# A change to a kernel

A Trainium2 kernel in Tile for eight cores. Each change is traced through the code before it is run; then its result is given, and at the end why.

## The inputs

From the reference program:

~~~python
kernel_name = 'mk_adaln_d1_jaxref_r8_dc369e'
~~~

The reference program's inputs, by name, type and shape, before any split over the cores:

~~~text
L0_attn_x: bfloat16 [16, 256, 128]
L0_attn_WQ_w: bfloat16 [128, 128]
L0_attn_WQ_b: bfloat16 [128]
L0_attn_WK_w: bfloat16 [128, 128]
L0_attn_WK_b: bfloat16 [128]
L0_attn_WV_w: bfloat16 [128, 128]
L0_attn_WV_b: bfloat16 [128]
L0_attn_Wo_w: bfloat16 [128, 128]
L0_attn_Wo_b: bfloat16 [128]
L0_ffn_router_w: bfloat16 [8, 128]
L0_ffn_w_fc: bfloat16 [8, 128, 512]
L0_ffn_b_fc: bfloat16 [8, 512]
L0_ffn_w_proj: bfloat16 [8, 512, 128]
L0_ffn_b_proj: bfloat16 [8, 128]
L0_c: bfloat16 [16, 128]
L0_wmod: bfloat16 [128, 768]
~~~

## The kernel

This version passes the check below. Lines that stand in the diff are not repeated here, as marked.

~~~python
import numpy as np
from concourse import mybir
F32 = mybir.dt.float32
BF = mybir.dt.bfloat16
U32 = mybir.dt.uint32
I32 = mybir.dt.int32
AF = mybir.ActivationFunctionType
ALU = mybir.AluOpType
CORES = ("core_a", "core_b", "hbm")
def input_shard_spec():
    return {"L0_attn_x": (CORES, None, None), "L0_c": (CORES, None)}
def _consts():
    import ml_dtypes
    rmt = np.zeros((128, 128), np.float32)
    for e in range(128):
        h, d = divmod(e, 8)
        if d < 4:
            rmt[e, h * 8 + d + 4] = 1.0
        else:
            rmt[e, h * 8 + d - 4] = -1.0
    freq = 1.0 / 10000.0 ** (2.0 * np.arange(4, dtype=np.float32) / 8)
    ang = np.arange(256, dtype=np.float32)[:, None] * freq[None, :].astype(np.float32)
    cos, sin = np.cos(ang), np.sin(ang)
    d = np.arange(128) % 4
    bfc = np.concatenate([np.eye(128, dtype=np.float32), rmt, cos.T[d], sin.T[d]], 1).astype(ml_dtypes.bfloat16)
    head_in_tile = (np.arange(128) % 32) // 8
    hm = (head_in_tile[:, None] == np.arange(4)[None, :]).astype(np.float32)
    iota8 = np.tile(np.arange(8, dtype=np.float32)[None, :], (128, 2))
    f = np.concatenate([hm, iota8], 1).astype(np.float32)
    return np.ascontiguousarray(bfc), np.ascontiguousarray(f)
def kernel(tc, ins, outs):
    nc = tc.nc
    cb_np, cf_np = _consts()
    cb_d = nc.inline_tensor(cb_np, name="constb")
    cf_d = nc.inline_tensor(cf_np, name="constf")
    SPLIT = (0, 1, 2)
    JOINT = (3, 4, 5, 6, 7)
    with (
        tc.sbuf_pool(name="c", bufs=1) as cp,
        tc.sbuf_pool(name="w", bufs=2) as wp,
# ... lines 41 to 277 stand in the diff
        acc = cp.tile([128, 4, 128], F32, name="acc")
        def mid(b, o):
            bs = slice(2 * b, 2 * b + 2)
            rc = wp.tile([128, 2, 16], F32, name="rc")
            nc.vector.reciprocal(rc[:], o[:, :, :, 8])
            on = wp.tile([128, 2, 16, 8], BF, name="on")
# ... lines 284 to 312 stand in the diff
            tg = wp.tile([128, 2], F32, name="tg")
            nc.scalar.activation(tg[:], df[:], AF.Tanh, scale=0.5)
# ... lines 315 to 352 stand in the diff
                    nc.tensor.matmul(py[:, i, :], lhsT=g[:, k, 128 * i : 128 * i + 128], rhs=wpj[:, e, k, :], start=(k == 0), stop=(k == 3))
            for i in range(nt):
                t = t0 + i
                nc.vector.scalar_tensor_tensor(
                    out=acc[:, t, :], in0=py[:, i, :], scalar=comb[:, t, e : e + 1], in1=acc[:, t, :], op0=ALU.mult, op1=ALU.add
                )
        pid = nc.sync.partition_id()
        ov = outs[0].rearrange("(r b) (p i) c -> b p r (i c)", r=8, i=2)
        def send(b):
            bs = slice(2 * b, 2 * b + 2)
            mine = cp.tile([128, 2, 128], BF, name=f"mine{b}")
            every = cp.tile([128, 8, 256], BF, name=f"every{b}")
            tmp = cp.tile([128, 2, 128], F32, name=f"tmp{b}")
            nc.vector.tensor_tensor(
                out=tmp[:], in0=acc[:, bs, :], in1=gbB[:, b, :].unsqueeze(1).broadcast_to([128, 2, 128]), op=ALU.mult
            )
            nc.vector.tensor_tensor(out=mine[:], in0=tmp[:], in1=x1[:, bs, :], op=ALU.add)
            with tc.collective(replica_groups=[list(range(8))], shared_outs=[every[:]], sems=1) as cc:
                (recv,) = cc.sems
                inc = cc.remote_dma_broadcast_einops(
                    every[:], mine[:].rearrange("p i c -> p (i c)"), remote_sem=recv, repeat="R p f -> S p R f"
                )
# ... lines 375 to 392 stand in the diff
~~~

## The check

Each version is built for the chip and then run in the instruction-level simulator with its race detector on. The run must end, and the outputs must be finite and agree with the reference within bounds. A version can fail by a data race, a semaphore race, a deadlock, NaN or inf, wrong values, a read of memory that it has not written, or a refusal by the build. The simulator fills memory that was never written with NaN and refuses most reads of bytes that still belong to an earlier tile. Tile gives a tile its slot at its first write; tiles of one tag take their slots in the order in which the code first writes them, while other ready work may be reordered; a deadlock over slots is found when the kernel is built.

## Change 1, to the kernel above

~~~diff
--- before.py
+++ after.py
@@ -41,237 +41,275 @@
         tc.psum_pool(name="pm", bufs=2) as pm,
         tc.psum_pool(name="pb", bufs=2) as pb,
         tc.psum_pool(name="po", bufs=2) as po,
+        tc.manual_schedule(),
     ):
+        tiny = cp.tile([128, 1], F32, name="tiny")
+        nc.vector.memset(tiny[:], 0.0)
+        tiny2 = cp.tile([128, 1], F32, name="tiny2")
+        nc.scalar.activation(tiny2[:], tiny[:], AF.Exp)
         x = cp.tile([128, 2, 2, 128], BF, name="x")
         xv = ins["L0_attn_x"].rearrange("b (p i) c -> p b (i c)", i=2)
         xd = x[:].rearrange("p b i c -> p b (i c)")
-        nc.sync.dma_start(out=xd[:, 0:1, :], in_=xv[:, 0:1, :])
         ct = cp.tile([2, 128], BF, name="ct")
-        nc.scalar.dma_start(out=ct[:], in_=ins["L0_c"][:, :])
         cbt = cp.tile([128, 768], BF, name="cbt")
-        nc.scalar.dma_start(out=cbt[:], in_=cb_d[:])
         wmod = cp.tile([128, 768], BF, name="wmod")
-        nc.sync.dma_start(out=wmod[:], in_=ins["L0_wmod"][:, :])
         wqk = cp.tile([128, 2, 128], BF, name="wqk")
-        nc.scalar.dma_start(out=wqk[:, 1, :], in_=ins["L0_attn_WK_w"][:, :])
-        nc.sync.dma_start(out=wqk[:, 0, :], in_=ins["L0_attn_WQ_w"][:, :])
-        bias4 = cp.tile([4, 128], BF, name="bias4")
-        for i, n in enumerate(("Q", "K", "V", "o")):
-            nc.gpsimd.dma_start(out=bias4[i : i + 1, :], in_=ins[f"L0_attn_W{n}_b"][:].unsqueeze(0))
+        bqk2 = cp.tile([2, 128], BF, name="bqk2")
+        bvo2 = cp.tile([2, 128], BF, name="bvo2")
         cft = cp.tile([128, 20], F32, name="cft")
-        nc.scalar.dma_start(out=cft[:], in_=cf_d[:])
         wv = cp.tile([128, 128], BF, name="wv")
-        nc.sync.dma_start(out=wv[:], in_=ins["L0_attn_WV_w"][:, :])
-        nc.sync.dma_start(out=xd[:, 1:2, :], in_=xv[:, 1:2, :])
         wo = cp.tile([128, 128], BF, name="wo")
-        nc.sync.dma_start(out=wo[:], in_=ins["L0_attn_Wo_w"][:, :])
         rw = cp.tile([8, 128], BF, name="rw")
-        nc.sync.dma_start(out=rw[:], in_=ins["L0_ffn_router_w"][:, :])
         bfr = cp.tile([32, 128], BF, name="bfr")
-        nc.sync.dma_start(out=bfr[:], in_=ins["L0_ffn_b_fc"].rearrange("e (k p) -> (e k) p", p=128))
         bpj = cp.tile([8, 128], BF, name="bpj")
-        nc.sync.dma_start(out=bpj[:], in_=ins["L0_ffn_b_proj"][:, :])
         wfc = cp.tile([128, 8, 512], BF, name="wfc")
         wpj = cp.tile([128, 8, 4, 128], BF, name="wpj")
+        nc.gpsimd.dma_start(out=wmod[:], in_=ins["L0_wmod"][:, :])
+        for i, n in enumerate(("Q", "K")):
+            nc.gpsimd.dma_start(out=bqk2[i : i + 1, :], in_=ins[f"L0_attn_W{n}_b"][:].unsqueeze(0))
+        nc.sync.dma_start(out=xd[:, 0:1, :], in_=xv[:, 0:1, :])
+        nc.sync.dma_start(out=ct[:], in_=ins["L0_c"][:, :])
+        nc.sync.dma_start(out=cbt[:], in_=cb_d[:])
+        nc.sync.dma_start(out=wqk[:, 1, :], in_=ins["L0_attn_WK_w"][:, :])
+        nc.sync.dma_start(out=wqk[:, 0, :], in_=ins["L0_attn_WQ_w"][:, :])
+        nc.sync.dma_start(out=xd[:, 1:2, :], in_=xv[:, 1:2, :])
+        nc.sync.dma_start(out=cft[:], in_=cf_d[:])
+        nc.sync.dma_start(out=wv[:], in_=ins["L0_attn_WV_w"][:, :])
+        nc.sync.dma_start(out=wo[:], in_=ins["L0_attn_Wo_w"][:, :])
+        nc.sync.dma_start(out=rw[:], in_=ins["L0_ffn_router_w"][:, :])
+        nc.sync.dma_start(out=bfr[:], in_=ins["L0_ffn_b_fc"].rearrange("e (k p) -> (e k) p", p=128))
+        nc.sync.dma_start(out=bpj[:], in_=ins["L0_ffn_b_proj"][:, :])
         for h in range(2):
             nc.sync.dma_start(out=wfc[:, 4 * h : 4 * h + 4, :], in_=ins["L0_ffn_w_fc"][4 * h : 4 * h + 4].rearrange("e c h -> c e h"))
             nc.sync.dma_start(
                 out=wpj[:, 4 * h : 4 * h + 4, :, :],
                 in_=ins["L0_ffn_w_proj"][4 * h : 4 * h + 4].rearrange("e (k p) c -> p e k c", p=128),
             )
-        ident = cbt[:, 0:128]
+        ident_late = cbt[:, 0:128]
         rmt = cbt[:, 128:256]
         cosT = cbt[:, 256:512]
         sinT = cbt[:, 512:768]
         hm = cft[:, 0:4]
-        iota8 = cft[:, 4:20].rearrange("p (i e) -> p i e", e=8)
-        tiny = cp.tile([128, 1], F32, name="tiny")
-        nc.vector.memset(tiny[:], 0.0)
-        tiny2 = cp.tile([128, 1], F32, name="tiny2")
-        nc.scalar.activation(tiny2[:], tiny[:], AF.Exp)
+        iota8 = cft[:, 4:12]
         ones = cp.tile([128, 128], BF, name="ones")
         nc.gpsimd.memset(ones[:], 1.0)
+        idt = cp.tile([128, 128], BF, name="idt")
+        nc.gpsimd.affine_select(
+            out=idt[:], in_=ones[:], pattern=[[1, 128]], base=0, channel_multiplier=-1, compare_op=ALU.is_equal, fill=0.0
+        )
+        ident = idt[:]
         zero = cp.tile([128, 288], BF, name="zero")
+        vaug = cp.tile([128, 4, 16, 9], BF, name="vaug")
         nc.gpsimd.memset(zero[:], 0.0)
-        vaug = cp.tile([128, 4, 16, 9], BF, name="vaug")
         nc.gpsimd.memset(vaug[:], 1.0)
+        for i, n in enumerate(("V", "o")):
+            nc.gpsimd.dma_start(out=bvo2[i : i + 1, :], in_=ins[f"L0_attn_W{n}_b"][:].unsqueeze(0))
         def layernorm(src, z):
             st = wp.tile([128, 2, 6], F32, name="st")
             mv = wp.tile([128, 2, 2], F32, name="mv")
             y = wp.tile([128, 2], F32, name="lny")
-            for i in range(2):
-                nc.vector.bn_stats(out=st[:, i, :], in_=src[:, i, :])
-            for i in range(2):
-                nc.vector.bn_aggr(out=mv[:, i, :], in_=st[:, i, :])
             v = wp.tile([128, 2], F32, name="lnv")
             t = wp.tile([128, 2], F32, name="lnt")
+            for i in range(2):
+                nc.vector.bn_stats(out=st[:, i, :], in_=src[:, i, :])
+            yield
+            for i in range(2):
+                nc.vector.bn_aggr(out=mv[:, i, :], in_=st[:, i, :])
             nc.vector.tensor_scalar(out=v[:], in0=mv[:, :, 1], scalar1=1e-5, scalar2=None, op0=ALU.add)
+            yield
             nc.vector.tensor_scalar(
-                out=t[:].bitcast(I32), in0=v[:].bitcast(I32), scalar1=1, scalar2=None, op0=ALU.logical_shift_right
-            )
-            nc.vector.tensor_scalar(
-                out=y[:].bitcast(I32), in0=t[:].bitcast(I32), scalar1=-1.0, scalar2=float(0x5F3759DF), op0=ALU.mult, op1=ALU.add
-            )
+                out=y[:].bitcast(I32), in0=v[:].bitcast(I32), scalar1=-0.5, scalar2=float(0x5F3759DF), op0=ALU.mult, op1=ALU.add
+            )
+            yield
             for _ in range(2):
                 nc.vector.tensor_tensor(out=t[:], in0=y[:], in1=y[:], op=ALU.mult)
+                yield
                 nc.vector.scalar_tensor_tensor(out=t[:], in0=t[:], scalar=-0.5, in1=v[:], op0=ALU.mult, op1=ALU.mult)
+                yield
                 nc.vector.scalar_tensor_tensor(out=y[:], in0=t[:], scalar=1.5, in1=y[:], op0=ALU.add, op1=ALU.mult)
+                yield
             for i in range(2):
                 nc.vector.tensor_scalar(
                     out=z[:, i, :], in0=src[:, i, :], scalar1=mv[:, i, 0:1], scalar2=y[:, i : i + 1], op0=ALU.subtract, op1=ALU.mult
                 )
+        def run(g, n=None):
+            k = 0
+            for _ in g:
+                k += 1
+                if k == n:
+                    return
         pt = pm.tile([128, 2], BF, name="pA", tag="A")
         nc.tensor.transpose(pt[:], ct[:], ident[0:2, 0:2])
         th = cp.tile([128, 2], F32, name="th")
-        cT = cp.tile([128, 2], F32, name="cT")
         nc.scalar.activation(th[:], pt[:], AF.Tanh, scale=0.5)
-        nc.vector.tensor_copy(cT[:], pt[:])
-        nc.vector.tensor_scalar(out=th[:], in0=th[:], scalar1=0.5, scalar2=0.5, op0=ALU.mult, op1=ALU.add)
+        z0 = wp.tile([128, 2, 128], BF, name="z")
+        z1 = wp.tile([128, 2, 128], BF, name="z")
+        ln0 = layernorm(x[:, 0], z0)
+        ln1 = layernorm(x[:, 1], z1)
+        run(ln0, 3)
         sil = cp.tile([128, 2], F32, name="sil")
-        nc.vector.tensor_tensor(out=sil[:], in0=th[:], in1=cT[:], op=ALU.mult)
         sp = cp.tile([128, 3, 2], BF, name="sp")
+        nc.vector.scalar_tensor_tensor(out=sil[:], in0=th[:], scalar=1.0, in1=pt[:], op0=ALU.add, op1=ALU.mult)
+        run(ln0, 1)
         nc.vector.tensor_copy(sp[:, 0, :], sil[:])
+        run(ln0, 1)
         nc.vector.tensor_tensor(out=sil[:], in0=sil[:], in1=sp[:, 0, :], op=ALU.subtract)
+        run(ln0, 1)
         nc.vector.tensor_copy(sp[:, 1, :], sil[:])
+        run(ln0, 1)
         nc.vector.tensor_tensor(out=sp[:, 2, :], in0=sil[:], in1=sp[:, 1, :], op=ALU.subtract)
-        pmod = pm.tile([128, 6, 2], F32, name="pA", tag="A")
-        for j in range(6):
-            for t in range(3):
-                nc.tensor.matmul(
-                    pmod[:, j, :], lhsT=wmod[:, j * 128 : (j + 1) * 128], rhs=sp[:, t, :], start=(t == 0), stop=(t == 2)
-                )
+        run(ln0)
         mod = cp.tile([128, 6, 2], F32, name="mod")
-        nc.vector.tensor_copy(mod[:], pmod[:])
         mod1 = cp.tile([128, 2, 2], F32, name="mod1")
-        nc.vector.tensor_scalar(
-            out=mod1[:], in0=mod[:].rearrange("p (a b) t -> p a b t", b=3)[:, :, 1, :], scalar1=1.0, scalar2=None, op0=ALU.add
-        )
         pqk = pm.tile([128, 2, 256], F32, name="pA", tag="A")
+        wqkT = cp.tile([128, 2, 256], BF, name="wqkT")
         for w in (1, 0):
             nc.tensor.matmul(pqk[:, w, :], lhsT=wqk[:, w, :], rhs=cbt[:, 0:256], start=True, stop=True)
-        wqkT = cp.tile([128, 2, 256], BF, name="wqkT")
         for w in (1, 0):
             nc.scalar.copy(wqkT[:, w, :], pqk[:, w, :])
-        pbc = pm.tile([128, 4], BF, name="pA", tag="A")
-        nc.tensor.transpose(pbc[:], bias4[:], ident[0:4, 0:4])
+        def modmm(js):
+            p = pm.tile([128, len(js), 2], F32, name="pA", tag="A")
+            for n, j in enumerate(js):
+                for t in range(3):
+                    nc.tensor.matmul(p[:, n, :], lhsT=wmod[:, j * 128 : (j + 1) * 128], rhs=sp[:, t, :], start=(t == 0), stop=(t == 2))
+            return p
+        pmod = modmm((0, 1))
+        nc.vector.tensor_scalar(out=mod[:, 0:2, :], in0=pmod[:], scalar1=0.5, scalar2=None, op0=ALU.mult)
+        nc.vector.tensor_scalar(out=mod1[:, 0, :], in0=mod[:, 1, :], scalar1=1.0, scalar2=None, op0=ALU.add)
         bcol = cp.tile([128, 4], BF, name="bcol")
-        nc.scalar.copy(bcol[:], pbc[:])
-        pbr = pm.tile([128, 4], F32, name="pA", tag="A")
-        nc.tensor.matmul(pbr[:, 0:2], lhsT=ident, rhs=bcol[:, 0:2], start=True, stop=True)
-        nc.tensor.matmul(pbr[:, 2:4], lhsT=rmt, rhs=bcol[:, 0:2], start=True, stop=True)
         bqk = cp.tile([128, 4], F32, name="bqk")
-        nc.scalar.copy(bqk[:], pbr[:])
         hT = cp.tile([128, 2, 256], BF, name="hT")
         qm = cp.tile([128, 2, 4, 256], BF, name="qm")
         kT = cp.tile([128, 2, 256], BF, name="kT")
         wvT = cp.tile([128, 128], BF, name="wvT")
-        def transpose_mod(z, dst, b, m):
-            p = pm.tile([128, 2, 128], BF, name="pA", tag="A")
-            for i in range(2):
-                nc.tensor.transpose(p[:, i, :], z[:, i, :], ident)
-            nc.vector.tensor_scalar(
-                out=dst, in0=p[:], scalar1=mod1[:, m, b : b + 1], scalar2=mod[:, 3 * m, b : b + 1], op0=ALU.mult, op1=ALU.add
-            )
-        def pre(b):
-            z = wp.tile([128, 2, 128], BF, name="z")
-            layernorm(x[:, b], z)
-            transpose_mod(z, hT[:, b, :].rearrange("c (p i) -> c i p", i=2), b, 0)
-            rhs = hT[:, b, :]
-            for w in (1, 0):
-                p = pm.tile([128, 2, 256], F32, name="pA", tag="A")
-                for r in range(2):
-                    nc.tensor.matmul(p[:, r, :], lhsT=wqkT[:, w, 128 * r : 128 * r + 128], rhs=rhs, start=True, stop=True)
-                t1 = wp.tile([128, 256], BF, name="t1")
-                t2 = wp.tile([128, 256], BF, name="t2")
-                nc.vector.scalar_tensor_tensor(out=t1[:], in0=p[:, 0, :], scalar=bqk[:, w : w + 1], in1=cosT, op0=ALU.add, op1=ALU.mult)
-                nc.vector.scalar_tensor_tensor(
-                    out=t2[:], in0=p[:, 1, :], scalar=bqk[:, 2 + w : 3 + w], in1=sinT, op0=ALU.add, op1=ALU.mult
-                )
-                if w == 1:
-                    nc.vector.tensor_tensor(out=kT[:, b, :], in0=t1[:], in1=t2[:], op=ALU.add)
-                else:
-                    t3 = wp.tile([128, 256], BF, name="t3")
-                    nc.vector.tensor_tensor(out=t3[:], in0=t1[:], in1=t2[:], op=ALU.add)
-                    for i in range(4):
-                        nc.vector.tensor_scalar(out=qm[:, b, i, :], in0=t3[:], scalar1=hm[:, i : i + 1], scalar2=None, op0=ALU.mult)
-            if b == 0:
-                pwv = pm.tile([128, 128], BF, name="pA", tag="A")
-                nc.tensor.transpose(pwv[:], wv[:], ident)
-                nc.scalar.copy(wvT[:], pwv[:])
-            pv = pm.tile([128, 2, 128], F32, name="pA", tag="A")
-            for i in range(2):
-                nc.tensor.matmul(pv[:, i, :], lhsT=hT[:, b, 128 * i : 128 * i + 128], rhs=wvT[:], start=True, stop=True)
-            nc.vector.tensor_copy(vaug[:, 2 * b : 2 * b + 2, :, 0:8], pv[:].rearrange("p i (h d) -> p i h d", d=8))
-        SC = 1.0 / np.sqrt(8.0).item()
-        def attn(b):
-            o = po.tile([128, 2, 16, 9], F32, name="o", tag="O")
-            nc.tensor.matmul(o[:].rearrange("p i h d -> p (i h d)"), lhsT=ones[:], rhs=zero[:], start=True, stop=False, skip_group_check=True)
-            for i in range(4):
-                for jp in range(2):
-                    s = pb.tile([128, 2, 512], F32, name="s", tag="S")
-                    for jj in range(2):
-                        j = 2 * jp + jj
-                        rows = slice(32 * j, 32 * j + 32)
-                        so = s[:, jj, 0:384].rearrange("p (g q) -> p g q", q=128)
-                        nc.tensor.matmul(
-                            so[:, 0:3:2, :], lhsT=kT[rows, b, 0:128], rhs=qm[rows, b, i, :].rearrange("p (g q) -> p g q", q=128),
-                            start=True, stop=False,
-                        )
-                    for jj in range(2):
-                        j = 2 * jp + jj
-                        rows = slice(32 * j, 32 * j + 32)
-                        nc.tensor.matmul(s[:, jj, 128:256], lhsT=kT[rows, b, 128:256], rhs=qm[rows, b, i, 128:256], start=False, stop=True)
-                    pT = wp.tile([128, 2, 3, 128], BF, name="pT", bufs=4)
-                    nc.scalar.activation(pT[:], s[:, :, 0:384].rearrange("p j (g q) -> p j g q", q=128), AF.Exp, scale=SC)
-                    nc.gpsimd.affine_select(
-                        out=pT[:, :, 0:2, :], in_=pT[:, :, 0:2, :], pattern=[[0, 2], [0, 2], [1, 128]], base=0, channel_multiplier=-1,
-                        compare_op=ALU.is_ge, fill=0.0,
-                    )
-                    for jj in range(2):
-                        h = 4 * (2 * jp + jj) + i
-                        nc.tensor.matmul(o[:, 1, h, :], lhsT=pT[:, jj, 2, :], rhs=vaug[:, 2 * b, h, :], start=False, stop=False, skip_group_check=True)
-                        nc.tensor.matmul(o[:, 0, h, :], lhsT=pT[:, jj, 0, :], rhs=vaug[:, 2 * b, h, :], start=False, stop=False, skip_group_check=True)
-                        nc.tensor.matmul(o[:, 1, h, :], lhsT=pT[:, jj, 1, :], rhs=vaug[:, 2 * b + 1, h, :], start=False, stop=True, skip_group_check=True)
-            return o
+        pz = pm.tile([128, 2, 128], BF, name="pA", tag="A")
+        for i in range(2):
+            nc.tensor.transpose(pz[:, i, :], z0[:, i, :], ident)
+        hv = hT[:, 0, :].rearrange("c (p i) -> c i p", i=2)
+        nc.scalar.activation(hv[:, 0, :], pz[:, 0, :], AF.Identity, scale=mod1[:, 0, 0:1], bias=mod[:, 0, 0:1])
+        nc.vector.tensor_scalar(out=hv[:, 1, :], in0=pz[:, 1, :], scalar1=mod1[:, 0, 0:1], scalar2=mod[:, 0, 0:1], op0=ALU.mult, op1=ALU.add)
+        pbc = pm.tile([128, 4], BF, name="pA", tag="A")
+        nc.tensor.transpose(pbc[:, 0:2], bqk2[:], ident[0:2, 0:2])
+        nc.scalar.copy(bcol[:, 0:2], pbc[:, 0:2])
+        pk = pm.tile([128, 2, 256], F32, name="pA", tag="A")
+        for r in range(2):
+            nc.tensor.matmul(pk[:, r, :], lhsT=wqkT[:, 1, 128 * r : 128 * r + 128], rhs=hT[:, 0, :], start=True, stop=True)
+        pbr = po.tile([128, 4], F32, name="pO", tag="O")
+        nc.tensor.matmul(pbr[:, 0:2], lhsT=ident, rhs=bcol[:, 0:2], start=True, stop=True)
+        nc.tensor.matmul(pbr[:, 2:4], lhsT=rmt, rhs=bcol[:, 0:2], start=True, stop=True)
+        nc.scalar.copy(bqk[:], pbr[:])
+        pq = pm.tile([128, 2, 256], F32, name="pA", tag="A")
+        for r in range(2):
+            nc.tensor.matmul(pq[:, r, :], lhsT=wqkT[:, 0, 128 * r : 128 * r + 128], rhs=hT[:, 0, :], start=True, stop=True)
+        run(ln1, 2)
+        t1 = wp.tile([128, 256], BF, name="t1")
+        t2 = wp.tile([128, 256], BF, name="t2")
+        nc.vector.scalar_tensor_tensor(out=t1[:], in0=pk[:, 0, :], scalar=bqk[:, 1:2], in1=cosT, op0=ALU.add, op1=ALU.mult)
+        nc.vector.scalar_tensor_tensor(out=t2[:], in0=pk[:, 1, :], scalar=bqk[:, 3:4], in1=sinT, op0=ALU.add, op1=ALU.mult)
+        nc.gpsimd.tensor_tensor(out=kT[:, 0, :], in0=t1[:], in1=t2[:], op=ALU.add)
+        q2 = wp.tile([128, 2, 256], BF, name="q2")
+        for r in range(2):
+            nc.scalar.activation(q2[:, r, :], pq[:, r, :], AF.Identity, bias=bqk[:, 2 * r : 2 * r + 1])
+        t1 = wp.tile([128, 256], BF, name="t1")
+        t2 = wp.tile([128, 256], BF, name="t2")
+        t3 = wp.tile([128, 256], BF, name="t3")
+        nc.vector.tensor_tensor(out=t1[:], in0=q2[:, 0, :], in1=cosT, op=ALU.mult)
+        nc.vector.tensor_tensor(out=t2[:], in0=q2[:, 1, :], in1=sinT, op=ALU.mult)
+        nc.vector.tensor_tensor(out=t3[:], in0=t1[:], in1=t2[:], op=ALU.add)
+        for i in range(4):
+            nc.vector.tensor_scalar(out=qm[:, 0, i, :], in0=t3[:], scalar1=hm[:, i : i + 1], scalar2=None, op0=ALU.mult)
+        pwv = pm.tile([128, 128], BF, name="pA", tag="A")
+        nc.tensor.transpose(pwv[:], wv[:], ident)
+        nc.scalar.copy(wvT[:], pwv[:])
+        pv = pm.tile([128, 2, 128], F32, name="pA", tag="A")
+        for i in range(2):
+            nc.tensor.matmul(pv[:, i, :], lhsT=hT[:, 0, 128 * i : 128 * i + 128], rhs=wvT[:], start=True, stop=True)
+        nc.scalar.copy(vaug[:, 0:2, :, 0:8], pv[:].rearrange("p i (h d) -> p i h d", d=8))
         gab = cp.tile([128, 2, 2], F32, name="gab")
         woT = cp.tile([128, 2, 128], BF, name="woT")
         xb = cp.tile([128, 2, 2, 128], F32, name="xb")
         gbB = cp.tile([128, 2, 128], F32, name="gbB")
         rwT = cp.tile([128, 8], BF, name="rwT")
         bfc = cp.tile([128, 32], F32, name="bfc")
+        def pre1():
+            b = 1
+            run(ln1)
+            p = pm.tile([128, 2, 128], BF, name="pA", tag="A")
+            yield
+            for i in range(2):
+                nc.tensor.transpose(p[:, i, :], z1[:, i, :], ident)
+            nc.vector.tensor_scalar(
+                out=hT[:, b, :].rearrange("c (p i) -> c i p", i=2), in0=p[:], scalar1=mod1[:, 0, b : b + 1], scalar2=mod[:, 0, b : b + 1],
+                op0=ALU.mult, op1=ALU.add,
+            )
+            yield
+            ps = {}
+            for w in (1, 0):
+                ps[w] = pm.tile([128, 2, 256], F32, name="pA", tag="A")
+                for r in range(2):
+                    nc.tensor.matmul(ps[w][:, r, :], lhsT=wqkT[:, w, 128 * r : 128 * r + 128], rhs=hT[:, b, :], start=True, stop=True)
+                t1 = wp.tile([128, 256], BF, name="t1")
+                t2 = wp.tile([128, 256], BF, name="t2")
+                nc.vector.scalar_tensor_tensor(out=t1[:], in0=ps[w][:, 0, :], scalar=bqk[:, w : w + 1], in1=cosT, op0=ALU.add, op1=ALU.mult)
+                nc.vector.scalar_tensor_tensor(
+                    out=t2[:], in0=ps[w][:, 1, :], scalar=bqk[:, 2 + w : 3 + w], in1=sinT, op0=ALU.add, op1=ALU.mult
+                )
+                if w == 1:
+                    nc.vector.tensor_tensor(out=kT[:, b, :], in0=t1[:], in1=t2[:], op=ALU.add)
+                    yield
+                else:
+                    t3 = wp.tile([128, 256], BF, name="t3")
+                    nc.vector.tensor_tensor(out=t3[:], in0=t1[:], in1=t2[:], op=ALU.add)
+                    for i in range(4):
+                        nc.vector.tensor_scalar(out=qm[:, b, i, :], in0=t3[:], scalar1=hm[:, i : i + 1], scalar2=None, op0=ALU.mult)
+                        if i == 0:
+                            yield
+            pv = pm.tile([128, 2, 128], F32, name="pA", tag="A")
+            for i in range(2):
+                nc.tensor.matmul(pv[:, i, :], lhsT=hT[:, b, 128 * i : 128 * i + 128], rhs=wvT[:], start=True, stop=True)
+            nc.vector.tensor_copy(vaug[:, 2:4, :, 0:8], pv[:].rearrange("p i (h d) -> p i h d", d=8))
         def prep2():
+            p = modmm((2, 3, 4, 5))
+            nc.vector.tensor_scalar(out=mod[:, 2:6, :], in0=p[:], scalar1=0.5, scalar2=None, op0=ALU.mult)
+            nc.vector.tensor_scalar(out=mod1[:, 1, :], in0=mod[:, 4, :], scalar1=1.0, scalar2=None, op0=ALU.add)
             gsg = cp.tile([128, 2, 2], F32, name="gsg")
             graw = mod[:].rearrange("p (a b) t -> p a b t", b=3)[:, :, 2, :]
             nc.vector.tensor_scalar(out=gsg[:], in0=graw, scalar1=0.0, scalar2=2.0, op0=ALU.is_ge, op1=ALU.mult)
             nc.vector.tensor_scalar(out=gsg[:], in0=gsg[:], scalar1=-1.0, scalar2=None, op0=ALU.add)
             nc.vector.tensor_tensor(out=gab[:], in0=graw, in1=gsg[:], op=ALU.mult)
             nc.vector.scalar_tensor_tensor(out=gab[:], in0=gab[:], scalar=0.25, in1=gsg[:], op0=ALU.max, op1=ALU.mult)
+            p = pm.tile([128, 42], BF, name="pA", tag="A")
+            nc.tensor.transpose(p[:, 0:8], rw[:], ident[0:8, 0:8])
+            nc.tensor.transpose(p[:, 8:40], bfr[:], ident[0:32, 0:32])
+            nc.tensor.transpose(p[:, 40:42], bvo2[:], ident[0:2, 0:2])
+            nc.vector.tensor_copy(rwT[:], p[:, 0:8])
+            nc.vector.tensor_copy(bfc[:], p[:, 8:40])
+            nc.vector.tensor_copy(bcol[:, 2:4], p[:, 40:42])
+            yield
             for b in range(2):
                 wog = wp.tile([128, 128], BF, name="wog")
+                dg = wp.tile([128, 2, 128], BF, name="dg")
+                ac = wp.tile([128, 1], F32, name="ac")
                 nc.vector.tensor_scalar(out=wog[:], in0=wo[:], scalar1=gab[:, 0, b : b + 1], scalar2=None, op0=ALU.mult)
                 p = pm.tile([128, 128], BF, name="pA", tag="A")
                 nc.tensor.transpose(p[:], wog[:], ident)
                 nc.vector.tensor_copy(woT[:, b, :], p[:])
+                nc.vector.tensor_scalar(out=dg[:, 1, :], in0=ident, scalar1=gab[:, 1, b : b + 1], scalar2=None, op0=ALU.mult)
+                yield
                 pr = pm.tile([128, 1], F32, name="pA", tag="A")
                 nc.tensor.matmul(pr[:], lhsT=woT[:, b, :], rhs=bcol[:, 2:3], start=True, stop=True)
-                ac = wp.tile([128, 1], F32, name="ac")
                 nc.vector.scalar_tensor_tensor(
                     out=ac[:], in0=bcol[:, 3:4], scalar=gab[:, 0, b : b + 1], in1=pr[:], op0=ALU.mult, op1=ALU.add
                 )
-                dg = wp.tile([128, 2, 128], BF, name="dg")
                 nc.vector.tensor_scalar(out=dg[:, 0, :], in0=ident, scalar1=ac[:], scalar2=None, op0=ALU.mult)
-                nc.vector.tensor_scalar(out=dg[:, 1, :], in0=ident, scalar1=gab[:, 1, b : b + 1], scalar2=None, op0=ALU.mult)
+                yield
                 pg = pm.tile([128, 2, 128], F32, name="pA", tag="A")
                 nc.tensor.matmul(pg[:], lhsT=ones[:], rhs=dg[:], start=True, stop=True)
                 nc.vector.tensor_tensor(
                     out=xb[:, b], in0=pg[:, 0, :].unsqueeze(1).broadcast_to([128, 2, 128]), in1=x[:, b], op=ALU.add
                 )
                 nc.vector.tensor_copy(gbB[:, b, :], pg[:, 1, :])
-            prw = pm.tile([128, 40], BF, name="pA", tag="A")
-            nc.tensor.transpose(prw[:, 0:8], rw[:], ident[0:8, 0:8])
-            nc.tensor.transpose(prw[:, 8:40], bfr[:], ident[0:32, 0:32])
-            nc.vector.tensor_copy(rwT[:], prw[:, 0:8])
-            nc.vector.tensor_copy(bfc[:], prw[:, 8:40])
+                yield
         x1 = cp.tile([128, 4, 128], F32, name="x1")
         h2T = cp.tile([128, 4, 128], BF, name="h2T")
         comb = cp.tile([128, 4, 8], F32, name="comb")
@@ -284,29 +322,45 @@
             nc.vector.tensor_tensor(
                 out=on[:], in0=o[:, :, :, 0:8], in1=rc[:].unsqueeze(3).broadcast_to([128, 2, 16, 8]), op=ALU.mult,
             )
+            yield
             p = pm.tile([128, 2, 128], BF, name="pA", tag="A")
             for i in range(2):
                 nc.tensor.transpose(p[:, i, :], on[:, i].rearrange("p h d -> p (h d)"), ident)
             oT = wp.tile([128, 256], BF, name="oT")
             nc.vector.tensor_copy(oT[:].rearrange("p (i q) -> p i q", i=2), p[:])
+            yield
             py = pm.tile([128, 2, 128], F32, name="pA", tag="A")
             for i in range(2):
                 nc.tensor.matmul(py[:, i, :], lhsT=oT[:, i:256:2], rhs=woT[:, b, :], start=True, stop=True)
             x1b = x1[:, bs, :]
             nc.vector.tensor_tensor(out=x1b, in0=py[:], in1=xb[:, b], op=ALU.add)
             z = wp.tile([128, 2, 128], BF, name="z")
-            layernorm(x1b, z)
-            transpose_mod(z, h2T[:, bs, :], b, 1)
+            ln = layernorm(x1b, z)
+            run(ln, 3)
+            yield
+            run(ln, 3)
+            yield
+            run(ln, 3)
+            yield
+            run(ln)
+            yield
+            p = pm.tile([128, 2, 128], BF, name="pA", tag="A")
+            for i in range(2):
+                nc.tensor.transpose(p[:, i, :], z[:, i, :], ident)
+            nc.vector.tensor_scalar(
+                out=h2T[:, bs, :], in0=p[:], scalar1=mod1[:, 1, b : b + 1], scalar2=mod[:, 3, b : b + 1], op0=ALU.mult, op1=ALU.add
+            )
+            yield
             pl = pm.tile([128, 2, 8], F32, name="pA", tag="A")
             for i in range(2):
                 nc.tensor.matmul(pl[:, i, :], lhsT=h2T[:, 2 * b + i, :], rhs=rwT[:], start=True, stop=True)
-            lg = wp.tile([128, 2, 8], F32, name="lg")
-            nc.vector.tensor_copy(lg[:], pl[:])
             m8 = wp.tile([128, 2, 8], F32, name="m8")
             ix = wp.tile([128, 2, 8], U32, name="ix")
             ixf = wp.tile([128, 2, 8], F32, name="ixf")
             gg = wp.tile([128, 2, 2], F32, name="gg")
             df = wp.tile([128, 2], F32, name="df")
+            lg = wp.tile([128, 2, 8], F32, name="lg")
+            nc.vector.tensor_copy(lg[:], pl[:])
             for i in range(2):
                 nc.vector.max(m8[:, i, :], lg[:, i, :])
             nc.vector.tensor_tensor(out=df[:], in0=m8[:, :, 0], in1=m8[:, :, 1], op=ALU.subtract)
@@ -315,38 +369,116 @@
             for i in range(2):
                 nc.vector.max_index(ix[:, i, :], m8[:, i, :], lg[:, i, :])
             nc.vector.tensor_copy(ixf[:], ix[:])
+            yield
             nc.vector.tensor_scalar(out=gg[:, :, 0], in0=tg[:], scalar1=0.5, scalar2=0.5, op0=ALU.mult, op1=ALU.add)
             nc.vector.tensor_scalar(out=gg[:, :, 1], in0=tg[:], scalar1=-0.5, scalar2=0.5, op0=ALU.mult, op1=ALU.add)
             c2 = wp.tile([128, 2, 2, 8], F32, name="c2")
             for i in range(2):
                 for k in range(2):
                     nc.vector.tensor_scalar(
-                        out=c2[:, k, i, :], in0=iota8[:, 0, :], scalar1=ixf[:, i, k : k + 1], scalar2=gg[:, i, k : k + 1],
+                        out=c2[:, k, i, :], in0=iota8, scalar1=ixf[:, i, k : k + 1], scalar2=gg[:, i, k : k + 1],
                         op0=ALU.is_equal, op1=ALU.mult,
                     )
             nc.vector.tensor_tensor(out=comb[:, bs, :], in0=c2[:, 0], in1=c2[:, 1], op=ALU.add)
             cbb = wp.tile([128, 2, 8], BF, name="cbb")
             nc.vector.tensor_copy(cbb[:], comb[:, bs, :])
+            yield
             pc = pm.tile([8, 2, 128], BF, name="pA", tag="A")
             for i in range(2):
                 nc.tensor.transpose(pc[:, i, :], cbb[:, i, :], ident)
             cT8 = wp.tile([8, 2, 128], BF, name="cT8")
             nc.vector.tensor_copy(cT8[:], pc[:])
+            yield
             pa = pm.tile([128, 2, 128], F32, name="pA", tag="A")
             for i in range(2):
                 nc.tensor.matmul(pa[:, i, :], lhsT=cT8[:, i, :], rhs=bpj[:], start=True, stop=True)
             nc.vector.tensor_copy(acc[:, bs, :], pa[:])
-        def ffn(e, t0, nt):
+        SC = 1.0 / np.sqrt(8.0).item()
+        os_ = {}
+        pts = {}
+        def scores(n):
+            b, i, jp = n // 8, (n % 8) // 2, n % 2
+            s = pb.tile([128, 2, 512], F32, name="s", tag="S")
+            for g in range(2):
+                for jj in range(2):
+                    rows = slice(64 * jp + 32 * jj, 64 * jp + 32 * jj + 32)
+                    if g == 0:
+                        nc.tensor.matmul(
+                            s[:, jj, 0:384].rearrange("p (g q) -> p g q", q=128)[:, 0:3:2, :], lhsT=kT[rows, b, 0:128],
+                            rhs=qm[rows, b, i, :].rearrange("p (g q) -> p g q", q=128), start=True, stop=False,
+                        )
+                    else:
+                        nc.tensor.matmul(s[:, jj, 128:256], lhsT=kT[rows, b, 128:256], rhs=qm[rows, b, i, 128:256], start=False, stop=True)
+            return s
+        def softmax(n, s):
+            pT = wp.tile([128, 2, 3, 128], BF, name="pT", bufs=4)
+            nc.scalar.activation(pT[:], s[:, :, 0:384].rearrange("p j (g q) -> p j g q", q=128), AF.Exp, scale=SC)
+            nc.gpsimd.affine_select(
+                out=pT[:, :, 0:2, :], in_=pT[:, :, 0:2, :], pattern=[[0, 2], [0, 2], [1, 128]], base=0, channel_multiplier=-1,
+                compare_op=ALU.is_ge, fill=0.0,
+            )
+            pts[n] = pT
+        def pv_mm(n):
+            b, i, jp = n // 8, (n % 8) // 2, n % 2
+            if n % 8 == 0:
+                os_[b] = po.tile([128, 2, 16, 9], F32, name="o", tag="O")
+                nc.tensor.matmul(
+                    os_[b][:].rearrange("p i h d -> p (i h d)"), lhsT=ones[:], rhs=zero[:], start=True, stop=False, skip_group_check=True
+                )
+            o, pT = os_[b], pts.pop(n)
+            for jj in range(2):
+                h = 4 * (2 * jp + jj) + i
+                for qt, g, kt in ((1, 2, 0), (0, 0, 0), (1, 1, 1)):
+                    nc.tensor.matmul(
+                        o[:, qt, h, :], lhsT=pT[:, jj, g, :], rhs=vaug[:, 2 * b + kt, h, :], start=False, stop=(g == 1), skip_group_check=True
+                    )
+        def chain(*gs):
+            for g in gs:
+                yield from g
+                yield
+        def step(g):
+            next(g, None)
+        ss = {0: scores(0), 1: scores(1)}
+        early = chain(pre1(), prep2())
+        m0 = m1 = None
+        for n in range(16):
+            softmax(n, ss.pop(n))
+            if n >= 1:
+                pv_mm(n - 1)
+            if n + 2 < 16:
+                ss[n + 2] = scores(n + 2)
+            if n == 9:
+                run(early)
+                m0 = mid(0, os_[0])
+            step(m0 if m0 is not None else early)
+        pv_mm(15)
+        m1 = mid(1, os_[1])
+        units = [(e, 0, 2) for e in SPLIT] + [(e, 0, 4) for e in JOINT] + [(e, 2, 2) for e in SPLIT]
+        def fc(u, half):
+            e, t0, nt = units[u]
             n = nt * 128
             rhs = h2T[:, t0 : t0 + nt, :].rearrange("c t p -> c (t p)")
-            g = wp.tile([128, 4, n], BF, name=f"g{nt}", bufs=2)
-            per = 512 // n
-            for kk in range(0, 4, 2 * per):
-                f = pb.tile([128, 2 * per, n], F32, name="f", tag="S")
-                for k in range(2 * per):
-                    nc.tensor.matmul(f[:, k, :], lhsT=wfc[:, e, 128 * (kk + k) : 128 * (kk + k) + 128], rhs=rhs, start=True, stop=True)
-                for k in range(2 * per):
-                    nc.scalar.activation(g[:, kk + k, :], f[:, k, :], AF.Gelu_apprx_tanh, bias=bfc[:, 4 * e + kk + k : 4 * e + kk + k + 1])
+            per = 1024 // n
+            f = pb.tile([128, per, n], F32, name="f", tag="S")
+            for k in range(per):
+                kk = per * half + k
+                nc.tensor.matmul(f[:, k, :], lhsT=wfc[:, e, 128 * kk : 128 * kk + 128], rhs=rhs, start=True, stop=True)
+            return f
+        def halves(u):
+            return units[u][2] // 2
+        gs_ = {}
+        def gelu(u, half, f):
+            e, t0, nt = units[u]
+            n = nt * 128
+            per = 1024 // n
+            if half == 0:
+                gs_[u] = wp.tile([128, 4, n], BF, name=f"g{nt}", bufs=2)
+            for k in range(per):
+                kk = per * half + k
+                nc.scalar.activation(gs_[u][:, kk, :], f[:, k, :], AF.Gelu_apprx_tanh, bias=bfc[:, 4 * e + kk : 4 * e + kk + 1])
+        def proj(u):
+            e, t0, nt = units[u]
+            g = gs_.pop(u)
             py = po.tile([128, nt, 128], F32, name="y", tag="O")
             for i in range(nt):
                 for k in range(4):
@@ -375,18 +507,24 @@
                 cc.wait_inc(recv, inc, acquire=[every[:]])
             with tc.If(pid == 0):
                 nc.sync.dma_start(out=ov[b], in_=every[:])
-        pre(0)
-        o0 = attn(0)
-        pre(1)
-        prep2()
-        o1 = attn(1)
-        mid(0, o0)
-        mid(1, o1)
-        for e in SPLIT:
-            ffn(e, 0, 2)
-        for e in JOINT:
-            ffn(e, 0, 4)
-        send(0)
-        for e in SPLIT:
-            ffn(e, 2, 2)
+        run(m0)
+        flow = [(u, hf) for u in range(len(units)) for hf in range(halves(u))]
+        fs = {}
+        for k in range(2):
+            if units[flow[k][0]][1:] == (0, 2):
+                fs[k] = fc(*flow[k])
+        run(m1, 3)
+        for k, (u, hf) in enumerate(flow):
+            gelu(u, hf, fs.pop(k))
+            if k < 2:
+                run(m1, 3 if k == 0 else 1)
+            elif k == 2:
+                run(m1)
+            if k + 2 < len(flow):
+                fs[k + 2] = fc(*flow[k + 2])
+            if hf == 0 and u > 0:
+                proj(u - 1)
+                if u == len(SPLIT) + len(JOINT):
+                    send(0)
+        proj(len(units) - 1)
         send(1)
~~~

### Trace

1. Hunks in order.
- `tc.manual_schedule()` joins the `with` list. The loads move to `nc.sync` and `nc.gpsimd`. `bias4` becomes `bqk2` and `bvo2`, and `iota8` becomes `cft[:, 4:12]`.
- `idt` comes from `affine_select` and replaces the loaded identity.
- `layernorm` becomes a generator with a one-step rsqrt seed. The silu becomes twice itself, with 0.5 applied to `mod`.
- Batch 0 is written straight-line, with `pbr` in tag "O". `pre1`, `prep2` and `mid` become generators on tag "A".
- Attention becomes `scores`/`softmax`/`pv_mm`, and the FFN becomes `fc`/`gelu`/`proj`. The send calls are interleaved.

2. New operands. `affine_select` computes j - p with `pattern=[[1, 128]]`, `channel_multiplier=-1`. `is_equal` keeps 1.0 on the diagonal, and `fill=0.0` covers the rest. `ones` and `idt` are SBUF and both ops are on GpSimd, core by core on the same partitions. `nc.gpsimd.tensor_tensor(out=kT[:, 0, :], ...)` touches SBUF only. The Trainium skill says GpSimd cannot access PSUM, and no new GpSimd operand is there. `in1=pt[:]` is the only PSUM tensor of its instruction. The Identity activations take `[128, 1]` F32 scale and bias, which ScalarE accepts as pointer operands.

3. Values. `sil` is (tanh(c/2)+1)*c, twice silu. `pmod` and the later `p` are both multiplied by 0.5 before use, so `mod[:, 0:2]` and `mod[:, 2:6]` are right. `mod1[:, 0]` uses index 1 and `mod1[:, 1]` index 4, as the old rearrange did. The seed -0.5*int + 0x5F3759DF replaces shift and negate. Fp32 rounding there costs a few tens of integer units out of 2^23 per binade, and two Newton rounds remain.

4. Biases. `bcol` columns 0 and 1 are Q and K from `bqk2`; columns 2 and 3 are V and o from `bvo2`. `bqk` columns are bq, bk, R·bq, R·bk. K uses 1 and 3; the Q activation uses `2 * r`, so 0 and 2. `q2` adds one bf16 rounding of q before the rotation, which is small beside the bf16 `qm` already used.

5. Is tag "A" (2 slots) ever asked for a third live tile in program order? First writes run `pt`, `pqk`, `pmod`, `pz`, `pbc`, `pk`, `pq`, `pwv`, `pv`. `pqk` comes after the `sil` read of `pt`. `pk` needs `pz`'s slot, and both readers of `pz` precede it. `pq` needs `pbc`'s slot, read by `nc.scalar.copy(bcol[:, 0:2], pbc[:, 0:2])`. `pwv` follows the reads of `pk`. Each slot wait therefore points back to an earlier instruction.

6. `pz[:, 0, :]` is read by ScalarE and `pz[:, 1, :]` by VectorE, in one bank. Two different engines reading one bank and quadrant collide according to the Trainium skill, so this needs an order. Tile's bank tracking serialises a same-bank pair of engines inside one tensor, and both reads name `pz`. The printed text gives no manual semaphore that would replace that.

7. Generator counts. `layernorm` yields 1, 2, 3, then six times in the loop: 9 in all. For `ln0`: 3, 1, 1, 1, 1, then the rest. `ln1` takes 2 and is finished by `run(ln1)` in `pre1`. Two sets of `st`/`mv`/`lny` are live over two slots. The third set opens in `mid(0)` after both ended. `z0` and `z1` are read before the third `z` is written.

8. Does batch 1 get its operands before `scores(8)`? That call is made at n = 6, after six steps (n = 0 to 5). `pre1` yields four times, and the fifth step finishes `qm[:, 1, 1:4]` and `vaug[:, 2:4]` before the yield in `chain`. So step 5 (at n = 4) completes it. `pv_mm(8)` at n = 9 reads `vaug[:, 2]` and `vaug[:, 3]`, written by then. Batch 0 reads `vaug[:, 0:2]`, filled by the scalar copy.

9. `prep2` yields 1 + 3 + 3. Steps at n = 5 to 8 cover the first yield and b = 0, and `run(early)` at n = 9 covers b = 1. `mid(0)` starts only then, so `xb`, `woT`, `rwT` and `bcol[:, 2:4]` are written. `os_[0]` is complete, since `pv_mm(7)` was issued at n = 8.

10. Tag "O", 2 slots: `pbr`, `o` for b = 0, `o` for b = 1 in `pbr`'s slot, read long before. `proj(0)` takes the slot of `os_[0]`, last read in the first step of `mid(0)`. `proj(1)` needs `os_[1]`, read in the first part of `run(m1, 3)`. Neither wait is circular.

11. Tag "S": two slots of 4 KiB, four banks; with 2 + 2 for A and O that makes 8. `scores(0)` and `scores(1)` open, `softmax(n)` precedes `scores(n + 2)`, and `scores(15)` is issued at n = 13. `fc` for k = 0 and 1 follows `softmax(15)`; then `gelu(k)` precedes `fc(k + 2)`. In `scores`, jj picks a separate bank, so the two row tiles never share one. `start=True` clears the bank, so columns 128 to 255 are overwritten.

12. FFN order. `units` are 3 of (e,0,2), 5 of (e,0,4), 3 of (e,2,2). `flow[3]` is unit 3, which needs `h2T[:, 2:4]`. It is issued at k = 1, after 3 + 3 + 1 yields of `m1`. `mid`'s seventh yield comes right after the `h2T` write. `run(m1)` at k = 2 completes `acc` and `comb` for b = 1, before `proj(3)` at k = 5. `proj(0)` at k = 1 needs b = 0 only, finished by `run(m0)`.

13. `g2` has two slots: unit 2's first write at k = 2 follows `proj(0)` at k = 1. `g4`: unit 5 opens at k = 7, after `proj(3)`. `send(0)` runs after `proj(7)`, when `acc[:, 0:2]` is final; the last units touch `acc[:, 2:4]`, and `send(1)` comes after `proj(10)`. The collective's remaining lines are unchanged, so nothing is claimed of them.

14. `pT` has 4 slots and a lag of one; `t1`, `t2`, `wog`, `dg` are each consumed before a third opens. The loads write into `bufs=1` tiles and wait for no slot; every reader names the same tile.

15. Weighing: every slot wait and every read points backward in program order, and the arithmetic is preserved apart from one rounding. The riskiest new access is `fc(*flow[3])` reading `h2T[:, 2:4]`, closed by `run(m1, 3 if k == 0 else 1)`. What is left is the behaviour of manual scheduling around the conditional and the extra rounding near a routing tie. The forecast is that the version will pass.

Verdict before the run: it passes the check (chance of passing: 80 in 100).

### Result

The version passed the check.

## Why change 1 passed

A near version read memory that it had not written, or went out of bounds:

~~~text
concourse.bass_interp.WorkerFailure: Worker process crashed during simulation: 1 (exit code 1), 2 (exit code 1), 3 (exit code 1), 4 (exit code 1), 5 (exit code 1), 6 (exit code 1), 7 (exit code 1), 8 (exit code 1)
Worker 1 raised RuntimeError: Attempt to read data for sbuf tensor h2T_274 (id: 64) accessed memory that's partially uninitialized
(The other workers' errors are in this exception's `raised`, and on stderr.)
~~~

From that version to this one:

~~~diff
--- before.py
+++ after.py
@@ -514,12 +514,13 @@
             if units[flow[k][0]][1:] == (0, 2):
                 fs[k] = fc(*flow[k])
+        run(m1, 3)
         for k, (u, hf) in enumerate(flow):
             gelu(u, hf, fs.pop(k))
-            if u == len(SPLIT) - 1:
+            if k < 2:
+                run(m1, 3 if k == 0 else 1)
+            elif k == 2:
                 run(m1)
             if k + 2 < len(flow):
                 fs[k + 2] = fc(*flow[k + 2])
-            for _ in range(4):
-                step(m1)
             if hf == 0 and u > 0:
                 proj(u - 1)
~~~

The easiest place to break was the two-ahead prefetch `fs[k + 2] = fc(*flow[k + 2])`. Flow entries 0 to 2 are units (e, 0, 2), which read only `h2T[:, 0:2]`. `flow[3]` is the first half of unit 3, (3, 0, 4), so its `rhs` also covers `h2T[:, 2:4]`, written by `mid(1)`. It is issued at k = 1.

In `mid`, the `h2T[:, bs, :]` write stands between the sixth and seventh yields. The passing code advances `m1` by 3 before the loop, 3 at k = 0 and 1 at k = 1, all ahead of that call. That makes 7 yields, so the write comes first in program order.

The near version drove `m1` with four `step(m1)` calls after the prefetch, and with `run(m1)` only at u = 2. When `fc(*flow[3])` was issued at k = 1, only 4 yields had passed, and `mid(1)` was still inside its layernorm. Its message names `h2T` and says "partially uninitialized". That fits: `m0` had written tiles 0 and 1, while tiles 2 and 3 were unwritten.

The deciding rule comes from the code and the message: a read traced before its write gets no dependency on it, so the write must come first in program order.

On a chip. No chip run of this version is shown, and a pass in the simulator leaves that open.

The trace in hindsight. Step 12 decided it: `flow[3]` is issued at k = 1 "after 3 + 3 + 1 yields", and the seventh follows the `h2T` write; the recount agrees.

Step 15 is incomplete in naming only "`run(m1, 3 if k == 0 else 1)`" as what closes the hazard. That line alone gives 4 yields, and 7 are needed; the `run(m1, 3)` before the loop supplies the other 3.

Step 15's "apart from one rounding" is false: besides `q2`, the rsqrt seed is computed differently, as step 3 says.

The pass settles, in the simulator, the doubts about manual scheduling and routing ties. It also shows no bank conflict reported on `pz`, where step 6 leaned on Tile's bank tracking. Step 13 left the collective's remaining lines aside.

To carry over. When a prefetch runs some units ahead of a producer split into yields, find the first unit that needs the wider slice and count the yields completed when its reader is issued, not when its result is used.
